# A change to a kernel

A Trainium2 kernel in Tile. Each change is traced through the code before it is run; then its result is given, and at the end why.

## The inputs

From the reference program:

~~~python
kernel_name = 'mk_decoder_postln_d2_seqx_r8_a44d4e'
~~~

The reference program's inputs, by name, type and shape:

~~~text
x: float32 [32, 128, 128]
ctx_1024: float32 [32, 128, 128]
mask_BxS2_bk0: bool [32, 128]
mask_Bx1xSxS2_ik1: int32 [32, 1, 128, 128]
L0_attn_Wk: float32 [128, 128]
L0_attn_Wv: float32 [128, 128]
L0_attn_Wr: float32 [128, 128]
L0_attn_Wo: float32 [128, 128]
L0_attn_spatial_decay: float32 [128]
L0_attn_spatial_first: float32 [128]
L0_attn_mix_k: float32 [128]
L0_attn_mix_v: float32 [128]
L0_attn_mix_r: float32 [128]
L0_xattn_sa_wq: float32 [128, 1024]
L0_xattn_sa_wk: float32 [128, 1024]
L0_xattn_sa_wv: float32 [128, 1024]
L0_xattn_sa_wo: float32 [1024, 128]
L0_xattn_sa_bo: float32 [128]
L0_xattn_ca_wq: float32 [128, 1024]
L0_xattn_ca_wk: float32 [128, 1024]
L0_xattn_ca_wv: float32 [128, 1024]
L0_xattn_ca_wo: float32 [1024, 128]
L0_xattn_ca_bo: float32 [128]
L0_xattn_ln1_g: float32 [128]
L0_xattn_ln1_b: float32 [128]
L0_xattn_ln2_g: float32 [128]
L0_xattn_ln2_b: float32 [128]
L0_xattn_ln3_g: float32 [128]
L0_xattn_ln3_b: float32 [128]
L0_xattn_fc1_w: float32 [128, 512]
L0_xattn_fc1_b: float32 [512]
L0_xattn_fc2_w: float32 [512, 128]
L0_xattn_fc2_b: float32 [128]
L0_ffn_norm_weight: float32 [128]
L0_ffn_gate_w: float32 [8, 128]
L0_ffn_w1: float32 [8, 256, 128]
L0_ffn_b1: float32 [8, 256]
L0_ffn_w2: float32 [8, 128, 256]
L0_ffn_b2: float32 [8, 128]
L1_attn_Wq: float32 [128, 128]
L1_attn_bq: float32 [128]
L1_attn_Wk: float32 [128, 128]
L1_attn_bk: float32 [128]
L1_attn_Wv: float32 [128, 128]
L1_attn_bv: float32 [128]
L1_attn_Wo: float32 [128, 128]
L1_attn_bo: float32 [128]
L1_xattn_Wq: float32 [128, 128]
L1_xattn_bq: float32 [128]
L1_xattn_Wk: float32 [128, 128]
L1_xattn_bk: float32 [128]
L1_xattn_Wv: float32 [128, 128]
L1_xattn_bv: float32 [128]
L1_xattn_Wo: float32 [128, 128]
L1_ffn_gate_w: float32 [8, 128]
L1_ffn_w1: float32 [8, 128, 448]
L1_ffn_w2: float32 [8, 448, 128]
L1_ffn_w3: float32 [8, 128, 448]
~~~

## The kernel

This version passes the check below. Parts that the changes do not touch are left out, as marked.

~~~python
from contextlib import ExitStack
import numpy as np
import concourse.bass as bass
import concourse.tile as tile
from concourse import mybir
from concourse.masks import make_identity
F32 = mybir.dt.float32
FR = mybir.dt.float32r
BF = mybir.dt.bfloat16
U8 = mybir.dt.uint8
I32 = mybir.dt.int32
AF = mybir.ActivationFunctionType
ALU = mybir.AluOpType
AX = mybir.AxisListType
PSUM = bass.MemoryType.PSUM
NEG = -3.4028234663852886e38
G = 4
GT = G * 128
SHIFT = {1: 0, 2: 0, 3: 4, 4: 0, 5: -24, 6: 8, 7: 0}
CUTS = 2
CAP = 40
W8 = 7
V9 = 5
BUFS = dict(big=5, v=8, qk=3, e=6, pt=4, xs=4, cs=5, xb=2, msk=2, res=2, x=4)
TAG = dict(y="x", rres="res", wstage="xs", sx="xs", sc="cs", mask0="msk", v="v", qk="qk", e="e", p="pt",
           o="big", sxb="xb", sres="res", ctx="res", fx="xs", fxb="v", fh="big", fres="res", x1="x", fres2="res", lt="res",
           mt="res", acc="xb", ct8="msk", mh="v", mres="res", parts="qk", stack="big", ob="v", ax="cs", at="pt", ar="pt",
           ap="e", ok="pt", ares="cs", oT="v", xwo="pt", mi="xb", m="msk", cx="xs", cc="v", xt="pt", xr="v", xp="e",
           xres="cs", pre="big", turn="xs", turnw="v", kT="xs", kh="x", kl="cs", hot="xs", d="big", w="e", hh="e", hl="qk",
           w2="pt", eo="big", kres="v", mx0="xs", mx1="cs", s0="msk", s1="xb", x="x")
BANKS = dict(mm=3, S=2, PT=2, PV=1)
BANK = dict(xT="PT", rproj="mm", rout="mm", vproj="PT", q="mm", k="mm", scores="S", pT="PT", pv="PV",
            oproj="mm", fc1="mm", fc2="S", logits="mm", logitsT="PT", cT="PT", hid="mm", outp="S", b2="PT", bank="PV",
            v9="mm", rope="mm", cross0="mm", cross1="S", mrow="PT", norm="PT", oT="S", aout="PT", one="mm", silu0="mm",
            silu1="S", xout="PT", turn="PT", turnw="PT", count="PT", disp0="S", disp1="mm", h1="mm", h3="S", h13="mm", eo="PT",
            eo0="PT", comb="mm")
L5 = dict(load=-2, pre=0, route=0, hid=4, outp=5, turn=5, post=6, done=7)
L6 = dict(pre=0, rope=2, v=3, part=5, spill=12, take=16, smax=19, mrow=19, mread=4, probs=29, values=30,
          norm=32, oproj=34, done=38)
L7 = dict(pre=1, one=2, v=3, part=4, spill=9, mask=13, take=13, probs=14, values=16, oproj=18, ln=22, done=24)
# ... lines 41 to 46 stand in the diff
        self.get = get
    def __getitem__(self, k):
        return self.get()[k]
class Net:
    def __init__(self, ctx, tc, a, ngroups):
        self.ctx, self.tc, self.nc, self.a, self.ng = ctx, tc, tc.nc, a, ngroups
        nc = self.nc
        self.cst = ctx.enter_context(tc.tile_pool(name="cst", bufs=1))
        self.wp = ctx.enter_context(tc.tile_pool(name="wp", bufs=1))
        self.ps = ctx.enter_context(tc.tile_pool(name="ps", bufs=1, space=PSUM))
        self.sm = ctx.enter_context(tc.tile_pool(name="sm", bufs=3))
        self.dp = ctx.enter_context(tc.tile_pool(name="dp", bufs=1, space=bass.MemoryType.DRAM))
        self.hand = {}
        self.pvz = self.dst = self.spare = self.spare2 = None
        self.wk = ctx.enter_context(tc.tile_pool(name="wk", bufs=1))
        self.ident = self.cst.tile([128, 128], F32, name="ident")
        make_identity(nc, self.ident)
        self.identb = self.cst.tile([128, 128], BF, name="identb")
        nc.gpsimd.tensor_copy(self.identb, self.ident)
        self.mhalf = self.cst.tile([128, G], F32, name="mhalf")
        nc.gpsimd.memset(self.mhalf, -0.5)
        self.rev = self.cst.tile([128, 8], F32, name="rev")
        nc.gpsimd.iota(self.rev, [[-1, 8]], base=8, channel_multiplier=0,
                       allow_small_or_imprecise_dtypes=True)
    def pst(self, use):
        tag = BANK[use]
        return self.ps.tile([128, 512], F32, name=tag, tag=tag, bufs=BANKS[tag])
    def t(self, use, shape=None, dt=F32, p=128):
        tag = TAG[use]
        return self.wk.tile([p] + (shape or [GT]), dt, name=tag, tag=tag, bufs=BUFS[tag])
    def tok(self, tag):
        return self.t(tag, [G, 128])
    def row(self, key, n=128, pool=None):
        t = (pool or self.cst).tile([128, n], F32, name="row_" + key)
        self.nc.sync.dma_start(out=t, in_=self.a[key].partition_broadcast(128))
        return t
    def col(self, key, n=1, pool=None):
        t = (pool or self.cst).tile([128, n], F32, name="col_" + key)
        self.nc.sync.dma_start(out=t, in_=self.a[key])
        return t
    def w8(self, dt=F32):
        return self.wp.tile([128, 2064], dt, name="w8", tag="w8", bufs=W8)
    def load(self, dst, key, lo=0):
        n = dst.shape[-1]
        self.nc.sync.dma_start(out=dst, in_=self.a[key][:, lo:lo + n])
        return dst
    def halves(self, st, hi, lo):
        self.nc.scalar.copy(hi, st)
        self.nc.gpsimd.tensor_tensor(lo, st, hi.bitcast(F32), ALU.subtract)
    def split_slab(self, key, lo=0, n=1024, t=None):
        if t is None:
            t = self.w8(FR)
        hi, lw = t[:, 0:n], t[:, n:2 * n]
        for c in range(0, n, 512):
            m = min(512, n - c)
            st = self.wp.tile([128, 512], F32, name="wst", tag="wst", bufs=1)[:, :m]
            self.nc.sync.dma_start(out=st, in_=self.a[key][:, lo + c:lo + c + m])
# ... lines 104 to 185 left out
    def rwkv_parts(self, g, done, cuts=1):
# ... lines 187 to 215 left out
        def proj(c):
            if c.start == 0:
                some("zb", "za", "sb", "sa")
            zb = st["zb"][:, c]
            nc.gpsimd.memset(zb[:, :, 0:1], 0.0)
            nc.gpsimd.memset(st["za"][:, c, 0:1], 0.0)
            for i in range(3):
                p = r3(self.pst("rproj"))[:, c]
                nc.tensor.matmul(out=p, lhsT=self.rw[:, i * 128:(i + 1) * 128], rhs=st[f"m{i}"][:, c],
                                 start=True, stop=True)
                if i == 0:
                    nc.scalar.activation(zb[:, :, 1:129], p, AF.Exp)
                    nc.scalar.activation(st["eku"][:, c], p, AF.Exp, bias=self.ru)
                elif i == 1:
                    nc.scalar.copy(st["v"][:, c], p)
                else:
                    nc.scalar.activation(st["er"][:, c], p, AF.Exp, scale=-1.0)
# ... lines 233 to 265 left out
        parts = (load, mix, proj, scan, ratio, out, post)
# ... lines 267 to 288 left out
    def xattn_units(self, g, getw, kv, done):
# ... lines 290 to 313 left out
        def proj(p):
            f = slice(p * 128, (p + 1) * 128)
            qp = self.pst("q")
            self.mm3(qp, w["wq"][0][:, f], w["wq"][1][:, f], st["xh"], st["xl"])
            qk = self.t("qk", [2, GT])
            qt, kt = qk[:, 0, :], qk[:, 1, :]
            nc.scalar.copy(qt, qp)
            kp = self.pst("k")
            self.mm3(kp, w["wk"][0][:, f], w["wk"][1][:, f], st["kh"], st["kl"])
            nc.vector.tensor_copy(kt, kp)
            st["q", p] = qt, kt
        def scores(p):
            qt, kt = st.pop(("q", p))
            msk = st["msk"]
            s = [self.pst("scores") for _ in range(2)]
            for b in range(G):
                t = slice(b * 128, (b + 1) * 128)
                for h in range(2):
                    r = slice(h * 64, h * 64 + 64)
                    nc.tensor.matmul(out=s[h][:, t], lhsT=qt[r, t], rhs=kt[r, t], start=True, stop=True)
            es = []
            for h in range(2):
                e = self.t("e")
                mx = self.sm.tile([128, G], F32, name="mx")
                nm = self.sm.tile([128, G], F32, name="nm")
                su = self.sm.tile([128, G], F32, name="su")
                ri = self.sm.tile([128, G], F32, name="ri")
                for b in range(G):
                    t = slice(b * 128, (b + 1) * 128)
                    nc.vector.tensor_tensor_reduce(e[:, t], s[h][:, t], msk[:, t], 1.0, NEG, ALU.add, ALU.max,
                                                   mx[:, b:b + 1])
                nc.gpsimd.tensor_scalar(nm, mx, -0.125, 0.0, ALU.mult, ALU.add)
                for b in range(G):
                    t = slice(b * 128, (b + 1) * 128)
                    nc.scalar.activation(e[:, t], e[:, t], AF.Exp, bias=nm[:, b:b + 1], scale=0.125,
                                         accum_out=su[:, b:b + 1])
                nc.vector.reciprocal(ri, su)
                e3 = e.rearrange("p (b j) -> p b j", j=128)
                nc.gpsimd.tensor_tensor(e3, e3, ri.unsqueeze(2).to_broadcast([128, G, 128]), ALU.mult)
                es.append(e)
            st["e", p] = es
        def values(p):
            es = st.pop(("e", p))
            pts = []
            for h in range(2):
                pt = self.pst("pT")
                for b in range(G):
                    t = slice(b * 128, (b + 1) * 128)
                    nc.tensor.transpose(pt[:, t], es[h][:, t], self.ident)
                ptt = self.t("p")
                if h == 0:
                    nc.scalar.copy(ptt, pt)
                else:
                    nc.vector.tensor_copy(ptt, pt)
                pts.append(ptt)
            st["pt", p] = pts
        def pv(p):
            pts = st.pop(("pt", p))
            o = self.pst("pv")
            for b in range(G):
                t = slice(b * 128, (b + 1) * 128)
                for h in range(2):
                    c = (p % 4) * 128 + h * 64
                    nc.tensor.matmul(out=o[h * 64:h * 64 + 64, t], lhsT=st["v"][p // 4, b][:, c:c + 64],
                                     rhs=pts[h][:, t], start=True, stop=True)
            if p % 4 == 0:
                st["ot", p // 4] = self.t("o", [4, GT])
            ot = st["ot", p // 4][:, p % 4, :]
            if p % 2 == 0:
                nc.scalar.copy(ot, o)
            else:
                nc.vector.tensor_copy(ot, o)
        def again():
            st["x"] = self.getx(g)
        def bias():
            x = st.pop("x")
            st["xb"] = self.tok("sxb")
            nc.gpsimd.tensor_tensor(st["xb"], x, w["bo"].unsqueeze(1).to_broadcast([128, G, 128]), ALU.add)
        def oproj():
            o = self.pst("oproj").rearrange("p (b d) -> p b d", d=128)
            for b in range(G):
                for p in range(8):
                    nc.tensor.matmul(out=o[:, b, :], lhsT=st["ot", p // 4][:, p % 4, b * 128:(b + 1) * 128],
                                     rhs=w["wo"][:, p * 128:(p + 1) * 128], start=p == 0, stop=p == 7)
            res = self.tok("sres")
            nc.vector.tensor_tensor(res, o, st["xb"], ALU.add)
# ... lines 400 to 407 stand in the diff
                    u.append((LAG["v0"] + b // 2, lambda b=b: vproj(0, b)))
            if p < 4:
                u.append((LAG["v1"], lambda b=p: vproj(1, b)))
            if p == 5:
                u += [(LAG["pv"], again), (LAG["pv"] + 1, bias)]
            if p == 7:
                u += [(LAG["oproj"], oproj), (LAG["oproj"] + 1, lambda: done(st["ln"]()))]
            units.append(u)
        return units
    def ctx_load(self, g):
        t = self.t("ctx")
        self.nc.sync.dma_start(out=t, in_=self.a["ctxT"][:, g * GT:(g + 1) * GT])
        return t
    def fc_w(self):
        w = {"gb": (self.row("ln3_g"), self.row("ln3_b"))}
        self.wx = self.w8(FR)
        w["f1"] = self.split_slab("fc1_w", 0, 512, self.wx)
        w["f2"] = self.load(self.w8()[:, 0:512] if self.spare2 is None else self.spare2, "fc2_w")
        w["b1"] = self.col("fc1_b", 4)
        w["b2"] = self.row("fc2_b")
        return w
    def fc_parts(self, g, getw, done):
        nc = self.nc
        w = Later(getw)
        st = {}
        def load():
            st["x"] = self.getx(g)
        def pre():
            x = st["x"]
            st["xh"], st["xl"] = self.split(self.xT_ps(x), "fx")
            xb = self.tok("fxb")
            nc.gpsimd.tensor_tensor(xb, x, w["b2"].unsqueeze(1).to_broadcast([128, G, 128]), ALU.add)
            st["xb"] = xb
        def fc1(f):
            c = slice(f * 128, (f + 1) * 128)
            hp = self.pst("fc1")
            self.mm3(hp, w["f1"][0][:, c], w["f1"][1][:, c], st["xh"], st["xl"])
            if f == 0:
                st["h"] = self.t("fh", [4, GT])
            nc.scalar.activation(st["h"][:, f, :], hp, AF.Gelu, bias=w["b1"][:, f:f + 1])
        def fc2():
            o = self.pst("fc2").rearrange("p (b d) -> p b d", d=128)
            for b in range(G):
                for f in range(4):
                    nc.tensor.matmul(out=o[:, b, :], lhsT=st["h"][:, f, b * 128:(b + 1) * 128],
                                     rhs=w["f2"][:, f * 128:(f + 1) * 128], start=f == 0, stop=f == 3)
            res = self.tok("fres")
            nc.vector.tensor_tensor(res, o, st["xb"], ALU.add)
            st["ln"] = self.ln(res, 1e-5, w["gb"])
            st["x1"] = self.tok("x1")
            nc.sync.dma_start(out=st["x1"], in_=self.x1[g])
        def post():
            res = self.tok("fres2")
            nc.vector.tensor_tensor(res, st["ln"](), st["x1"], ALU.add)
            st["ln"] = self.ln(res, 1e-5)
        return [load, pre] + [lambda f=f: (fc1(f), fc1(f + 1)) for f in (0, 2)] + [fc2, post,
                                                                                         lambda: done(st["ln"]())]
# ... lines 465 to 635 left out
            s = self.wp.tile([128, 4128], BF, name="w8", tag="w8", bufs=W8)
# ... lines 637 to 692 left out
    def att_units(self, g, getw, done):
# ... lines 694 to 734 left out
        def smax(j):
            b, pq = j // 2, j % 2
            s = cross(j, 0)
            if j == 0:
                st["mx"] = sm.tile([128, 2, 2, 8, 2], F32, name="amx", bufs=3)
            for par in range(2):
                nc.vector.reduce_max(st["mx"][:, b // 2, par, pq * 4:pq * 4 + 4, b % 2],
                                     s[par].rearrange("p (k j) -> p k j", j=128), AX.X)
        def mrow(h):
            tp = self.pst("mrow")
            nc.tensor.transpose(tp[0:32, 0:128], st["mx"][:, h].rearrange("p a q b -> p (a q b)"), self.ident)
            p = sm.tile([32, 2, 128], BF, name="m2", bufs=2)
            nc.scalar.activation(p[:, 0, :], tp[0:32, 0:128], AF.Copy, scale=-1.0)
            nc.vector.scalar_tensor_tensor(p[:, 1, :], tp[0:32, 0:128], -1.0, p[:, 0, :], ALU.mult, ALU.subtract)
            st["m", h] = p
        def mwrite(h):
            d = self.dp.tile([2, 32, 128], BF, name="d_m", tag="d_m", bufs=4)
            nc.sync.dma_start(out=d.rearrange("a r i -> r a i"), in_=st.pop(("m", h)))
            st["m", h] = d
        def mread(h):
            d = st.pop(("m", h))
            for par in range(2):
                nc.sync.dma_start(out=st["s", h][par * 64 + 48:par * 64 + 50, :, 0, :],
                                  in_=d[:, par * 16:par * 16 + 16, :].rearrange("a (q b) i -> a q (b i)", b=2))
        def probs(j):
            s = cross(j, 1)
            st["p", j] = []
            for par in range(2):
                p = self.t("ap")
                nc.scalar.activation(p, s[par], AF.Exp, scale=8 ** -0.5)
                st["p", j].append(p)
        def values(j):
            st["ob", j // 2] = self.values9(j, st["v", j // 2], st.pop(("p", j)), st.get(("ob", j // 2)))
        def norm(b):
            ob = st.pop(("ob", b))
            tp = self.pst("norm")
            for s in range(4):
                nc.tensor.transpose(tp[:, s * 128:(s + 1) * 128], ob[:, s * 128:(s + 1) * 128], self.ident)
            tv = tp.rearrange("p (h c) -> p h c", c=32)
            r = sm.tile([128, 16], F32, name="ar")
            nc.vector.reciprocal(r, tv[:, :, 8])
            if b == 0:
                st["ok"] = self.t("ok", [G, 16, 8])
            nc.vector.tensor_tensor(st["ok"][:, b], tv[:, :, 0:8], r.unsqueeze(2).to_broadcast([128, 16, 8]), ALU.mult)
        def again():
            st["x"] = self.getx(g)
        def bias():
            st["res"] = self.tok("ares")
            nc.gpsimd.tensor_tensor(st["res"], st.pop("x"), bc(w["bo"]), ALU.add)
        def oproj():
            tp = self.pst("oT")
            for b in range(G):
                nc.tensor.transpose(tp[:, b * 128:(b + 1) * 128], st["ok"][:, b].rearrange("p h d -> p (h d)"),
                                    self.ident)
            oT = self.t("oT")
            nc.scalar.copy(oT, tp)
            o = self.pst("aout").rearrange("p (b d) -> p b d", d=128)
            for b in range(G):
                nc.tensor.matmul(out=o[:, b, :], lhsT=oT[:, b * 128:(b + 1) * 128], rhs=w["wo"],
                                 start=True, stop=True)
            res = st.pop("res")
            nc.vector.tensor_tensor(res, o, res, ALU.add)
            st["ln"] = self.ln(res, 1e-5, act=True)
# ... lines 798 to 805 stand in the diff
                for i in range(2):
                    u += [(L6["rope"] + 4 * i, lambda i=i: rope(i, 0)), (L6["rope"] + 2 + 4 * i, lambda i=i: rope(i, 1)),
                          (L6["part"] + 4 * i, lambda i=i: part(i))]
            if j % 4 == 0:
                u.append((L6["take"], lambda h=h: take(h)))
            if j % 4 == 3:
                m = L6["mrow"]
                u += [(m, lambda h=h: mrow(h)), (m + 2, lambda h=h: mwrite(h)), (m + L6["mread"], lambda h=h: mread(h))]
            if odd:
                u.append((L6["norm"], lambda b=j // 2: norm(b)))
            if j == 5:
                u += [(L6["norm"] - 2, again), (L6["norm"], bias)]
            if j == 7:
                o = L6["oproj"]
                u += [(o, oproj), (L6["done"], lambda: done(st["ln"](), nc.scalar))]
            units.append([p if len(p) > 2 else (*p, -p[0]) for p in u])
        return units
    def xat_w(self):
        w = {}
        if not hasattr(self, "wx"):
            self.wx = self.w8(FR)
        w["w"] = self.split_slab("x1_w", 0, 384, self.wx[:, 1024:1792])
        w["wo"] = self.load(self.t("xwo"), "x1_wo")
        self.nc.gpsimd.tensor_scalar(w["wo"], w["wo"], 0.5 * 8 ** -0.5, 0.0, ALU.mult, ALU.add)
        w["bv"] = (self.w9 if hasattr(self, "w9") else self.pad9())[:, 640:768]
        self.nc.sync.dma_start(out=w["bv"], in_=self.a["x1_bv"].partition_broadcast(128))
        w["b"] = self.col("x1_b", 2)
        return w
    def xat_units(self, g, getw, done):
        nc = self.nc
        w = Later(getw)
        st = {}
        b3 = lambda t: t.rearrange("p (b s) -> p b s", s=128)
        def load():
            st["x"] = self.getx(g)
            st["c"] = self.ctx_load(g)
        def mload():
            st["mi"] = self.t("mi", [G, 128], I32)
            nc.sync.dma_start(out=st["mi"], in_=self.a["mask1"][:, g * G:(g + 1) * G, :])
        def mask():
            st["m"] = self.t("m", [G, 128], BF)
            nc.vector.tensor_scalar(st["m"], st.pop("mi"), 0.0, -1e9, ALU.is_equal, ALU.mult)
        def pre():
            st["xh"], st["xl"] = self.split(self.xT_ps(st.pop("x")), "cx")
            st["kh"], st["kl"] = self.split(st.pop("c"), "cc")
        def one(i, xh, xl):
            f = slice(i * 128, i * 128 + 128)
            qp = self.pst("one")
            self.mm3(qp, w["w"][0][:, f], w["w"][1][:, f], xh, xl)
            t1 = self.t("xt")
            nc.scalar.activation(t1, qp, AF.Identity, bias=w["b"][:, i:i + 1])
            st["t", i] = t1
        def part(i):
            if i == 0:
                st["p"] = self.parts()
            self.parts3(st.pop(("t", i)), [st["p"][:, a, i, :] for a in range(3)], self.t("xr"), i == 1)
        def spill():
            st["d"] = self.spill(g + self.ng, st.pop("p"))
        def take(h):
            st["s", h] = self.stack(st["d"], h)
        def vproj(b):
            st["v", b] = self.v9proj(g + self.ng, b, st["kh"], st["kl"], w["w"][0][:, 256:384], w["w"][1][:, 256:384],
                                     w["bv"])
        def probs(j):
            b, pq = j // 2, j % 2
            t = slice(b % 2 * 128, b % 2 * 128 + 128)
            s = [self.pst("silu1" if j % 2 else "silu0") for _ in range(2)]
            for par in range(2):
                nc.tensor.matmul(out=s[par], lhsT=self.identb,
                                 rhs=st["m"][:, b, :].unsqueeze(1).to_broadcast([128, 4, 128]), start=True, stop=False)
            for k in range(4):
                for par in range(2):
                    r = slice(par * 64, par * 64 + 64)
                    nc.tensor.matmul(out=s[par][:, k * 128:(k + 1) * 128], lhsT=st["s", b // 2][r, pq * 4 + k, 1, t],
                                     rhs=st["s", b // 2][r, pq * 4 + k, 0, t], start=False, stop=k == 3)
            ps = []
            for par in range(2):
                p = self.t("xp")
                nc.scalar.activation(p, s[par], AF.Tanh, scale=0.5 * 8 ** -0.5)
                nc.vector.scalar_tensor_tensor(p, p, 1.0, s[par], ALU.add, ALU.mult)
                ps.append(p)
            st["p", j] = ps
        def values(j):
            st["ob", j // 2] = self.values9(j, st["v", j // 2], st.pop(("p", j)), st.get(("ob", j // 2)))
        def oproj(b):
            ob = st.pop(("ob", b))
            if b == 0:
                st["op"] = self.pst("xout").rearrange("p (b d) -> p b d", d=128)
            for s in range(4):
                nc.tensor.matmul(out=st["op"][:, b, :], lhsT=ob[:, s * 128:(s + 1) * 128],
                                 rhs=w["wo"][:, s * 128:(s + 1) * 128], start=s == 0, stop=s == 3)
            if b == G - 2:
                st["x"] = self.getx(g)
            if b == G - 1:
                res = self.tok("xres")
                nc.vector.tensor_tensor(res, st["op"], st["x"], ALU.add)
# ... lines 902 to 908 stand in the diff
                for i in range(2):
                    u += [(L7["one"] + 2 * i, lambda i=i: one(i, *((st["kh"], st["kl"]) if i else (st["xh"], st["xl"])))),
                          (L7["part"] + 2 * i, lambda i=i: part(i))]
            if j % 4 == 0:
                u.append((L7["take"], lambda h=j // 4: take(h)))
            if j % 2:
                u.append((L7["oproj"], lambda b=j // 2: oproj(b)))
            if j == 7:
                u += [(L7["ln"], lambda: st.update(y=st["ln"]())), (L7["done"], lambda: done(st["y"]))]
            units.append([p if len(p) > 2 else (*p, -p[0]) for p in u])
        return units
    def cap_w(self):
        nc = self.nc
        w = {}
        w["g"] = self.gate_w("m1_gate")
        w["w2"] = self.dp.tile([4, 128, 2, 1024], F32, name="d_w2")
        w["d13"] = self.dp.tile([7, 128, 2, 1024], F32, name="d_w13")
        w["tri"] = self.cst.tile([128, 128], BF, name="tri")
        nc.sync.dma_start(out=w["tri"], in_=self.a["tri"])
        w["slot"] = self.cst.tile([128, 8, CAP], F32, name="slot")
        nc.gpsimd.iota(w["slot"], [[0, 8], [1, CAP]], base=1, channel_multiplier=0,
                       allow_small_or_imprecise_dtypes=True)
        w["w13"] = []
        return w
    def presplit(self, key, i, d):
        nc = self.nc
        t = self.t("pre", [2, 1024], FR)
        for c in range(0, 1024, 512):
            st = self.wp.tile([128, 512], F32, name="wst", tag="wst", bufs=1)
            nc.sync.dma_start(out=st, in_=self.a[key][:, i * 1024 + c:i * 1024 + c + 512])
            self.halves(st, t[:, 0, c:c + 512], t[:, 1, c:c + 512])
        nc.gpsimd.dma_start(out=d[i], in_=t.bitcast(F32))
    def cap_w13(self, w, i):
        t = self.w8(FR)[:, 0:2048].rearrange("p (z c) -> p z c", z=2)
        self.nc.sync.dma_start(out=t.bitcast(F32), in_=w["d13"][i])
        w["w13"].append((t[:, 0, :], t[:, 1, :]))
    def turn(self, c, use):
        nc = self.nc
        tp = self.pst(use)
        for k in range(3):
            n = min(3, 8 - 3 * k) * CAP
            nc.tensor.transpose(tp[0:n, k * 128:k * 128 + 128], c[:, k * 3 * CAP:k * 3 * CAP + n], self.ident)
        t = self.t(use, [384])
        nc.scalar.copy(t[0:3 * CAP, 0:256], tp[0:3 * CAP, 0:256])
        nc.vector.tensor_copy(t[0:2 * CAP, 256:384], tp[0:2 * CAP, 256:384])
        return t
    def cap_sg(self, sg, getw, done):
        nc, sm = self.nc, self.sm
        w = Later(getw)
        st = {}
        NB = 2 * G
        e8 = lambda t: t.unsqueeze(2).to_broadcast([128, NB, 8])
        def load(i):
            st["x", i] = self.getx(2 * sg + i)
        def pre(i):
            x = st.pop(("x", i))
            st["T", i] = self.split(self.xT_ps(x), "kT")
            xf = x.rearrange("p b d -> p (b d)")
# ... lines 967 to 1003 left out
            nc.vector.tensor_tensor(d, w["slot"], st["pos"][:, bb, :].unsqueeze(2).to_broadcast([128, 8, CAP]),
                                    ALU.is_equal)
# ... lines 1006 to 1074 left out
            i, b = bb // G, bb % G
            if b == 0:
                st["res", i] = self.tok("kres")
            es = self.turn(st["eo"][i][:, b].rearrange("p e c -> p (e c)"), "turn")
            ct = st.pop(("ct", bb))
            o = self.pst("comb")
            for k in range(3):
                n = min(3 * CAP, 8 * CAP - k * 3 * CAP)
                nc.tensor.matmul(out=o[:, 0:128], lhsT=ct[0:n, k * 128:k * 128 + 128],
                                 rhs=es[0:n, k * 128:k * 128 + 128], start=k == 0, stop=k == 2)
            nc.vector.tensor_tensor(st["res", i][:, b, :], o[:, 0:128], st["x", i][:, b, :], ALU.add)
            if b == G - 1:
                st["ln", i] = self.ln(st.pop(("res", i)), 1e-5)
        def post(i):
            done(2 * sg + i, st.pop(("ln", i))())
        return dict(load=load, pre=pre, logit=logit, route=route, dispatch=dispatch, weigh=weigh, hid=hid, w2load=w2load,
                    outp=outp, combine=combine, post=post)
    def cap_units(self, nsg, getw, done):
        D = L8["start"]
        P = [dict(self.cap_sg(sg, getw, done), first=sg == 0) for sg in range(nsg)]
        units = [[] for _ in range(9 * nsg + 1)]
        def mixed(sg):
            new, old = (P[k] if 0 <= k < nsg else None for k in (sg, sg - 1))
            for b in range(2 * G):
                if new:
                    new["dispatch"](b)
                if old:
                    if b == 1:
                        old["outp"](7)
                    if b >= 2:
                        old["combine"](b - 2)
                    if b == G + 3:
                        old["post"](0)
            if old:
                for b in (2 * G - 2, 2 * G - 1):
                    old["combine"](b)
                old["post"](1)
        def expert(p, e):
            p["w2load"](e)
            p["hid"](e, (0, 1))
            if e:
                p["outp"](e - 1)
            p["hid"](e, (2, 3))
            for b in (((2 * e - 8, 2 * e - 7) if e > 3 else ()) if p["first"] else (e,)):
                p["weigh"](b)
        for sg in range(nsg + 1):
            u = units[9 * sg]
            u.append((D, lambda sg=sg: mixed(sg)))
            if sg < nsg:
                p = P[sg]
                for i in range(2):
                    u += [(i, lambda p=p, i=i: p["load"](i)), (i + L8["pre"], lambda p=p, i=i: p["pre"](i)),
                          (i + L8["logit"], lambda p=p, i=i: p["logit"](i)),
                          (D + i + L8["load"], lambda p=p, i=i: p["load"](i))]
                u.append((L8["route"], p["route"]))
                u += [(D + 1 + e, lambda p=p, e=e: expert(p, e)) for e in range(8)]
        return units
# ... lines 1132 to 1137 stand in the diff
        R = range(ngroups)
        w = {}
        on = lambda k: first <= k < last
        put = lambda k, g: lambda x, queue=None: n.putx(g, x, k == last - 1, queue)
        get = lambda k: lambda: w[k]
        n.stage = [0] * ngroups
        n.src = [a["xtok"][:, g * G:(g + 1) * G, :] for g in R]
        n.x1 = [a["x0tok"][:, g * G:(g + 1) * G, :] for g in R] if first else [None] * ngroups
        make = {1: lambda: n.xattn_w("sa", 1), 2: lambda: n.xattn_w("ca", 2), 3: n.fc_w,
                4: n.moe_w, 5: n.att_w, 6: n.xat_w, 7: n.cap_w}
        items = []
        def load(k):
            if on(k) and k not in w:
                w[k] = make[k]()
        def place(us, at, step=1):
            for i, u in enumerate(us):
                for lag, f, *rank in u:
                    items.append((at + (i + lag) * step, rank[0] if rank else lag, f))
        def ahead(at, f):
            if at < 0:
                f()
            else:
                items.append((at, 0, f))
        N = 8 * ngroups
        first_unit = {}
        at = 0
        for k in range(1, 8):
            if on(k):
                first_unit[k] = at = max(at + SHIFT[k], 0)
                at += {3: 0 if on(4) else N + 8, 7: 0}.get(k, N)
        if on(0):
            n.rwkv_setup()
            for g, r in enumerate(n.rwkv_parts(g, put(0, g), 1 if g or not on(1) else CUTS) for g in R):
                if g and on(1):
                    place([r], 8 * g - 8)
                else:
                    pipeline((t, 0, f) for t, f in r)
        if on(1):
            load(1)
            for g in R:
                place(n.xattn_units(g, get(1), False, put(1, g)), first_unit[1] + 8 * g)
        if on(2):
            ahead(first_unit[2] - AHEAD[2], lambda: load(2))
            for g in R:
                place(n.xattn_units(g, get(2), True, put(2, g)), first_unit[2] + 8 * g)
        if on(3):
            u = first_unit[3]
            FCS = [FC[k] for k in ("load", "pre", "fc1", "fc1", "fc2", "post", "done")]
            ahead(u - AHEAD[3], lambda: load(3))
            for g in R:
                for i, f in zip(FCS, n.fc_parts(g, get(3), put(3, g))):
                    place([[(0, f)]], max(u + 8 * g + i, 0) if on(2) else u + 8 * g + i + 11)
        if on(4):
            u = first_unit[4]
            ahead(u - AHEAD[4], lambda: load(4))
            ahead(u + 2, lambda: w[4].update(w2=n.load(n.w8()[:, 0:2048], "moe_w2")))
            for g in R:
                place(n.moe_units(g, get(4), put(4, g)), u + 8 * g)
        if on(5):
            u = first_unit[5]
            ahead(u - AHEAD[5], lambda: load(5))
            for g in R:
                place(n.att_units(g, get(5), put(5, g)), u + 8 * g)
        if on(6):
            u = first_unit[6]
            ahead(u - AHEAD[6], lambda: load(6))
            for g in R:
                place(n.xat_units(g, get(6), put(6, g)), u + 8 * g)
        if on(7):
            u = first_unit[7]
            ahead(u - AHEAD[7], lambda: load(7))
            for i in range(11):
                k, j, d = ("m1_w2", i, "w2") if i < 4 else ("m1_w13", i - 4, "d13")
                ahead(u - AHEAD[7] + 3 * i, lambda k=k, j=j, d=d: n.presplit(k, j, w[7][d]))
# ... lines 1212 to 1218 stand in the diff
    pairs = lambda w: c(w.reshape(8, 128, 128).transpose(1, 0, 2).reshape(128, 1024))
    d = {
        "xtok": c(i["x"].transpose(1, 0, 2)),
        "xT": c(i["x"].transpose(2, 0, 1).reshape(128, 4096)),
        "ctxT": c(i["ctx_1024"].transpose(2, 0, 1).reshape(128, 4096)),
        "mask0": c(i["mask_BxS2_bk0"].reshape(4096)),
        "rwkv_w": c(np.concatenate([i["L0_attn_" + n].T for n in ("Wk", "Wv", "Wr", "Wo")], axis=1)),
        "rwkv_v": c(np.stack([i["L0_attn_" + n] for n in
                              ("mix_k", "mix_v", "mix_r", "spatial_decay", "spatial_first")], axis=1)),
    }
    for n in ("sa", "ca"):
        for k in ("wq", "wk", "wv"):
            d[f"{n}_{k}"] = c(i[f"L0_xattn_{n}_{k}"])
        d[f"{n}_wo"] = pairs(i[f"L0_xattn_{n}_wo"])
        d[f"{n}_bo"] = c(i[f"L0_xattn_{n}_bo"])
    for n in ("ln1_g", "ln1_b", "ln2_g", "ln2_b", "ln3_g", "ln3_b"):
        d[n] = c(i["L0_xattn_" + n])
    d["fc1_w"] = c(i["L0_xattn_fc1_w"])
    d["fc2_w"] = c(i["L0_xattn_fc2_w"].reshape(4, 128, 128).transpose(1, 0, 2).reshape(128, 512))
    d["fc1_b"] = c(i["L0_xattn_fc1_b"].reshape(4, 128).T)
    d["fc2_b"] = c(i["L0_xattn_fc2_b"])
    d["moe_w1"] = c(i["L0_ffn_w1"].transpose(2, 0, 1).reshape(128, 2048))
    d["moe_w2"] = c(i["L0_ffn_w2"].reshape(8, 128, 2, 128).transpose(3, 0, 2, 1).reshape(128, 2048))
    d["moe_b1"] = c(i["L0_ffn_b1"].reshape(16, 128).T)
    d["moe_b2"] = c(i["L0_ffn_b2"])
    d["moe_nw"] = c(i["L0_ffn_norm_weight"].reshape(128, 1))
    d["moe_gate"] = c(i["L0_ffn_gate_w"].T)
    order = np.array([(2 * q + r) * 8 + k for k in range(8) for r in range(2) for q in range(8)])
    partner = np.array([o + 4 if o % 8 < 4 else o - 4 for o in order])
    w = [i["L1_attn_Wq"], i["L1_attn_Wk"]]
    d["a1_w"] = c(np.concatenate([w[0][:, order], w[0][:, partner], w[1][:, order], w[1][:, partner],
                                  i["L1_attn_Wv"]], axis=1))
    b = [i["L1_attn_bq"], i["L1_attn_bk"]]
    d["a1_b"] = c(np.stack([b[0][order], b[0][partner], b[1][order], b[1][partner]], axis=1))
    d["a1_bv"] = c(i["L1_attn_bv"])
    d["a1_bo"] = c(i["L1_attn_bo"])
    heads = np.array([2 * (pq * 4 + k) + par for pq in range(2) for par in range(2) for k in range(4)])
    rows = (heads[:, None] * 8 + np.arange(8)).reshape(128)
    d["a1_wo"] = c(i["L1_attn_Wo"][rows])
    inv = (np.float32(1.0) / np.power(np.float32(10000.0), np.arange(0, 8, 2, dtype=f) / np.float32(8))).astype(f)
    ang = np.arange(128, dtype=f)[None, :] * inv[order % 4][:, None]
    d["a1_cos"] = c(np.cos(ang).astype(f))
    d["a1_sin"] = c((np.sin(ang) * np.where(order % 8 < 4, -1, 1).astype(f)[:, None]).astype(f))
    import ml_dtypes
    pad = np.zeros((16, 2, 8, 2, GT), ml_dtypes.bfloat16)
    pad[:2, :, :, 1] = 1
    d["pad_bf"] = pad
    d["x1_w"] = c(np.concatenate([i["L1_xattn_Wq"].T[:, order], i["L1_xattn_Wk"].T[:, order], i["L1_xattn_Wv"].T], axis=1))
    d["x1_b"] = c(np.stack([i["L1_xattn_bq"][order], i["L1_xattn_bk"][order]], axis=1))
    d["x1_bv"] = c(i["L1_xattn_bv"])
    wo = np.zeros((4, 4, 32, 128), f)
    wo[:, :, :8] = i["L1_xattn_Wo"].T[rows].reshape(4, 4, 8, 128)
    d["x1_wo"] = c(wo.reshape(4, 128, 128).transpose(1, 0, 2).reshape(128, 512))
    d["mask1"] = c(i["mask_Bx1xSxS2_ik1"][:, 0].transpose(2, 0, 1))
    d["m1_gate"] = c(i["L1_ffn_gate_w"].T)
    w1, w3, w2 = (i["L1_ffn_" + n] for n in ("w1", "w3", "w2"))
    d["m1_w13"] = c(np.concatenate([w1[:, :, :384], w1[:, :, 384:], w3[:, :, 384:], w3[:, :, :384]], axis=2)
# ... lines 1276 to 1281 left out
def kernel(**inputs):
# ... lines 1283 to 1286 left out
    for name, v in prep({k: np.asarray(v) for k, v in inputs.items()}).items():
# ... lines 1288 to 1294 left out
~~~

## The check

Each version is built for the chip and then run in the instruction-level simulator with its race detector on. The run must end, and the outputs must be finite and agree with the reference within bounds. A version can fail by a data race, a semaphore race, a deadlock, NaN or inf, wrong values, a read of memory that it has not written, or a refusal by the build. The simulator fills memory that was never written with NaN and refuses most reads of bytes that still belong to an earlier tile. Tile gives a tile its slot at its first write; tiles of one tag take their slots in the order in which the code first writes them, while other ready work may be reordered; a deadlock over slots is found when the kernel is built.

## Change 1, to the kernel above

~~~diff
--- before.py
+++ after.py
@@ -41,6 +41,8 @@
 L8 = dict(pre=3, logit=4, route=8, load=7, start=11)
 FC = dict(load=-11, pre=-10, fc1=-8, fc2=-7, post=-6, done=-5)
 AHEAD = {2: 8, 3: 32, 4: 24, 5: 20, 6: 40, 7: 164}
+ROWS, COLS = 1000, 2000
+ORDERED = 8
 LAG = dict(pre=1, proj=2, v0=1, v1=6, scores=3, values=5, pv=6, oproj=7)
 class Later:
     def __init__(self, get):
@@ -400,8 +402,8 @@
             st["ln"] = self.ln(res, 1e-5, w["gb"])
         units = []
         for p in range(8):
-            u = [(LAG["proj"], lambda p=p: proj(p)), (LAG["scores"], lambda p=p: scores(p)),
-                 (LAG["values"], lambda p=p: values(p)), (LAG["pv"], lambda p=p: pv(p))]
+            u = [(LAG["proj"], lambda p=p: proj(p)), (LAG["scores"], lambda p=p: scores(p), ROWS),
+                 (LAG["values"], lambda p=p: values(p)), (LAG["pv"], lambda p=p: pv(p), COLS)]
             if p == 0:
                 u += [(0, load), (LAG["pre"], pre)]
                 for b in range(G):
@@ -798,8 +800,8 @@
         units = []
         for j in range(8):
             h, odd = j // 4, j % 2
-            u = [(L6["smax"], lambda j=j: smax(j)), (L6["probs"], lambda j=j: probs(j), 2),
-                 (L6["values"], lambda j=j: values(j), 1)]
+            u = [(L6["smax"], lambda j=j: smax(j), ROWS + 1), (L6["probs"], lambda j=j: probs(j), ROWS + 2),
+                 (L6["values"], lambda j=j: values(j), COLS)]
             if j == 0:
                 u += [(0, load), (L6["pre"], pre), (L6["spill"], spill)]
                 u += [(L6["v"] + 2 * b, lambda b=b: vproj(b)) for b in range(G)]
@@ -902,7 +904,7 @@
                 st["ln"] = self.ln(res, 1e-5)
         units = []
         for j in range(8):
-            u = [(L7["probs"], lambda j=j: probs(j), 2), (L7["values"], lambda j=j: values(j), 1)]
+            u = [(L7["probs"], lambda j=j: probs(j), ROWS), (L7["values"], lambda j=j: values(j), COLS)]
             if j == 0:
                 u += [(0, load), (L7["pre"], pre), (L7["spill"], spill), (L7["mask"] - 2, mload), (L7["mask"], mask)]
                 u += [(L7["v"] + b, lambda b=b: vproj(b)) for b in range(G)]
@@ -1132,6 +1134,10 @@
 def pipeline(items):
     for _, _, f in sorted(items, key=lambda z: (round(z[0], 3), z[1])):
         f()
+def in_order(tc, items, until):
+    with tc.manual_schedule(engines={mybir.EngineType.PE}):
+        pipeline(z for z in items if round(z[0], 3) < until)
+    pipeline(z for z in items if round(z[0], 3) >= until)
 def build(tc, a, ngroups=8, first=0, last=8):
     with ExitStack() as ctx:
         n = Net(ctx, tc, a, ngroups)
@@ -1212,7 +1218,7 @@
             for k in range(7):
                 ahead((u - 30 + 4 * k if k < 4 else u - 3 if k == 4 else u + 10 + k) if on(6) else -1, lambda k=k: n.cap_w13(w[7], k))
             place(n.cap_units(max(ngroups // 2, 1), get(7), lambda g, x: put(7, g)(x)), u)
-        pipeline(items)
+        in_order(tc, items, first_unit[7] + ORDERED if on(7) else 1e9)
 def prep(i):
     c = np.ascontiguousarray
     f = np.float32
~~~

### Trace

1. The hunks in order.
- Constants: `ROWS, COLS = 1000, 2000` and `ORDERED = 8`. No memory is touched.
- `xattn_units`: `scores` gets rank ROWS and `pv` gets COLS. Tags touched include S, `qk`, `e`, PV, `pt` and `big`.
- `att_units`: `smax` gets ROWS+1, `probs` ROWS+2, `values` COLS. Touched are, among others, the `cross` banks (mm and S), the `amx` tile, `e` and PV.
- `xat_units`: `probs` gets ROWS and `values` COLS. Touched are, among others, mm, S, `e` and PV.
- `in_order` is new. It emits items below a limit inside `tc.manual_schedule` for the PE and the rest after it.
- `build` calls `in_order` with limit `first_unit[7] + 8`, or 1e9.

2. How ranks act. `place` appends `(at + (i + lag) * step, rank[0] if rank else lag, f)`, and `pipeline` sorts by `(round(z[0], 3), z[1])`. Rank therefore only decides order among items of equal time. Equal ranks keep insertion order, because the sort is stable. In `att_units` and `xat_units`, a two-element item receives rank `-p[0]`, minus its lag.

3. `xattn_units`. For group start 0, `proj(p)` is at p+2, `scores(p)` at p+3, `values(p)` at p+5 and `pv(p)` at p+6.
- At time 8 the order was proj(6), scores(5), values(3), pv(2). It becomes proj(6), values(3), scores(5), pv(2).
- Is a producer overtaken? scores(5) needs proj(5) from time 7, values(3) needs scores(3) from time 6, and pv(2) needs values(2) from time 7. All are in earlier units.
- `e` has 6 slots. Values now frees two tiles before scores takes two, so demand falls. `pt` still holds two pairs across values and pv, which is 4 of 4, as before. `qk` order is unchanged.
- The first four `vproj(1, b)` calls end at time 9, and pv(4), which reads `st["v"][1, b]`, is at 10.
- `oproj` is at 7+7=14 and pv(7) at 13, so the late rank of pv does not pass it. At time 14 the next group's pv(0) now allocates its `big` tile after the old oproj, which lowers demand.

4. `xat_units`. `probs(j)` is at j+14 and `values(j)` at j+16. Within a unit, probs now comes after everything ranked by lag, then values.
- `take(0)` and `mask` are at 13, before probs(0) at 14. oproj(0) is at 1+18=19, after values(1) at 17.
- `e`: three pairs can now be wanted at once, which is 6 of 6.
- Does the overlap with `att_units` exceed that? Attention's last group has probs at start5+85 to +92. The cross stage starts at start5+72, so its probs run from +86. At +88 cross probs(2) needs a pair while cross j=0, cross j=1 and one attention pair hold all six.
- The attention pair is freed by attention `values` at +88, later in the code. The PE work between them is cross scores in mm and attention scores in S, neither of which needs an `e` slot. The PE reaches `values`, reads tiles already written, and frees the pair. The printed lines show no cycle here; `values9` and `cross` bodies are left out.

5. `att_units`, the moved items against their unit neighbours. `L6` has `smax=19` and `mrow=19`.
- `smax(j)` is at j+19.
- For `j % 4 == 3`, `u += [(m, lambda h=h: mrow(h)), ...]` puts `mrow(h)` at j+19 too.
- mrow(0) and smax(3) are therefore both at 22; mrow(1) and smax(7) are both at 26.

6. Which comes first at 22? Before, `(L6["smax"], ...)` had two elements and so rank -19, and `mrow` also had -19. The list starts with smax, so stable sorting kept smax(3) first. After the change smax(3) has rank 1001 and mrow(0) still has -19. The new order is mrow(0), then smax(3).

7. Does mrow(0) need smax(3)? `smax` writes `st["mx"][:, b // 2, par, pq * 4:pq * 4 + 4, b % 2]`.
- j=0: b=0, pq=0 writes `[:, 0, par, 0:4, 0]`, and creates the `amx` tile at time 19.
- j=1 writes `[:, 0, par, 4:8, 0]`; j=2 writes `[:, 0, par, 0:4, 1]`.
- j=3: b=1, pq=1 writes `[:, 0, par, 4:8, 1]`.
- `mrow` transposes `st["mx"][:, h].rearrange("p a q b -> p (a q b)")`, all 32 columns of half 0. Eight of those columns (2 par × 4) come only from smax(3).

8. Can anything else supply or order those bytes? The tile comes from `sm.tile([128, 2, 2, 8, 2], F32, name="amx", bufs=3)`, and no memset or other printed write fills it. Dependencies follow the order of tracing, so smax(3), emitted after the transpose, becomes a write after that read rather than its producer. Program order on the PE only pins the wrong order. For group 0 the slot is fresh and those bytes are never-written NaN. mrow(1) at 26 lacks smax(7)'s columns `[:, 1, par, 4:8, 1]` in the same way.

9. Would it stop elsewhere first? `st["mx"]` exists by time 19, so there is no missing key. mwrite(0) at 24 and mread(0) at 26 come later and would only carry the bad maxima into probs. The transpose reads its whole input, so the read is certain whenever stage 5 runs.

10. `in_order`. Items below the limit are emitted first and the others after, both sorted by the same key, so the split does not reorder. A PE in code order can stall if a released slot depends on later PE work; the sites in steps 3 and 4 showed none. Left-out bodies (`cross`, `values9`, the moe units) are not judged.

11. Weighing. The certain fault is mrow reading eight `amx` columns before smax(3) writes them, from the first group of the attention stage. A slot deadlock at build is possible only through unprinted code. NaN in later results would be a consequence of the same read. The forecast is a read of unwritten memory.

Verdict before the run: it reads memory that it has not written, or goes out of bounds (chance of passing: 4 in 100).

### Result

The version deadlocked.

~~~text
DeadlockException: Deadlock detected!
Tile msk_20505 (needed by I-20506, InstTensorScalarPtr from kernel.py::849) is waiting for a slot of tag 'msk' (without tag= or offset=, a tile's tag is its name) of pool 'wk' (bufs=2); all of that tag's slots are held by msk_19596, msk_20117.
Tile xb_21095 (needed by I-21096, InstDMACopy from kernel.py::846) is waiting for a slot of tag 'xb' (without tag= or offset=, a tile's tag is its name) of pool 'wk' (bufs=2); all of that tag's slots are held by xb_20410, xb_20755.
Tile w8_21867 (needed by I-21868, InstDMACopy from kernel.py::945) is waiting for a slot of tag 'w8' (without tag= or offset=, a tile's tag is its name) of pool 'wp' (bufs=7); all of that tag's slots are held by w8_13826, w8_15687, w8_20720, w8_20890, w8_21060, w8_21230, w8_9696.
Tile res_20957 (needed by I-20958, InstDMACopy from kernel.py::421) is waiting for a slot of tag 'res' (without tag= or offset=, a tile's tag is its name) of pool 'wk' (bufs=2); all of that tag's slots are held by res_20244, res_20617.
Tile S_19865 (needed by I-19867, InstMatmult from kernel.py::734) is waiting for a slot of tag 'S' (without tag= or offset=, a tile's tag is its name) of pool 'ps' (bufs=2); all of that tag's slots are held by S_19847, S_19848.
Tile e_19859 (needed by I-19860, InstActivation from kernel.py::886) is waiting for a slot of tag 'e' (without tag= or offset=, a tile's tag is its name) of pool 'wk' (bufs=6); all of that tag's slots are held by e_19703, e_19706, e_19748, e_19751, e_19764, e_19766.
If the tiles on a line above must be live at the same time, raise bufs= for their tag or give some of them another tag.
  line 1297, in kernel: with tile.TileContext(nc, schedule_with_timeline_sim=True) as tc:
~~~

## Why change 1 failed

Another version passed the same check. Against the failing version:

~~~diff
--- before.py
+++ after.py
@@ -812,7 +812,7 @@
                 u.append((L6["take"], lambda h=h: take(h)))
             if j % 4 == 3:
                 m = L6["mrow"]
-                u += [(m, lambda h=h: mrow(h)), (m + 2, lambda h=h: mwrite(h)), (m + L6["mread"], lambda h=h: mread(h))]
+                u += [(m + 1, lambda h=h: mrow(h)), (m + 2, lambda h=h: mwrite(h)), (m + L6["mread"], lambda h=h: mread(h))]
             if odd:
                 u.append((L6["norm"], lambda b=j // 2: norm(b)))
             if j == 5:
@@ -1218,7 +1218,7 @@
             for k in range(7):
                 ahead((u - 30 + 4 * k if k < 4 else u - 3 if k == 4 else u + 10 + k) if on(6) else -1, lambda k=k: n.cap_w13(w[7], k))
             place(n.cap_units(max(ngroups // 2, 1), get(7), lambda g, x: put(7, g)(x)), u)
-        in_order(tc, items, first_unit[7] + ORDERED if on(7) else 1e9)
+        in_order(tc, items, first_unit[5] + ORDERED if on(5) else 1e9)
 def prep(i):
     c = np.ascontiguousarray
     f = np.float32
~~~

The build found a slot cycle on the TensorE queue, which `manual_schedule` holds to code order. The ranks put `probs` of `xat_units` (ROWS) before `probs` of `att_units` (ROWS + 2), and all `values` (COLS) last. Before, `values` (rank 1) preceded `probs` (rank 2).

Count from the start of stage 5. Attention's last group runs probs(j) at 85+j and values one unit later. The cross stage starts at 72, so probs(i) runs at 86+i and values at 88+i.

At 89 the six `e` slots hold cross 1, cross 2 and attention 3. The message fits: 19703/19706 and 19748/19751 are spaced for Tanh plus one more instruction, 19764/19766 for Exp alone (pairing likely).

Cross probs(3) is odd, so `"silu1"` takes both S banks (S_19847, S_19848), and its Tanh waits for e_19859. Attention probs(4), next on the queue, waits for S_19865. The `values` that would free `e` stand behind it. The other waits listed likely follow from this one.

`first_unit[5] + ORDERED` ends the forced order before this overlap. The ranks stay, but `values` may be scheduled ahead of the blocked scores. That removes the cycle. The rule comes from the message and the code's ordering.

On a chip. The build stops while the instructions are being ordered, so no program exists and nothing reaches a chip.

The trace in hindsight. Step 4 went wrong. It counted all six `e` slots as held at 88, then closed with "cross scores in mm and attention scores in S". That is true only for even j: `self.pst("silu1" if j % 2 else "silu0")` and `silu1="S"` put odd j in S, where `BANKS` gives two. One more unit, at 89, shows the queue stopped before `values`. Step 10 repeated the false close.

Steps 5 to 8 hold by the printed code: rank -19 puts `mrow` ahead of smax(3), whose eight columns it reads. That fault is not run here, and the passing version does not have it, since `m + 1` moves `mrow` one unit later. Step 11 ranked it first, although a slot deadlock is found while building, before any simulated read. Its claim that a slot deadlock was possible only through unprinted code is false too: the tables `BANK`, `BANKS` and `BUFS`, the lags and the ranks that make the cycle are all printed.

To carry over. When one engine is forced into code order and consumers are ranked after producers, count the live tiles of each shared tag through both parities of an alternating bank. Check whether any instruction ahead of the freeing one needs a slot held by work that itself waits for that freeing.
